# A change to a kernel

A Trainium2 kernel in Tile. Each change is traced through the code before it is run; then its result is given, and at the end why.

## The inputs

From the reference program:

~~~python
kernel_name = 'mk_xattn_seq_d2_seqx_r2_b4c051'
~~~

The reference program's inputs, by name, type and shape:

~~~text
x: float32 [4, 1024, 512]
ctx_1024: float32 [4, 64, 512]
L0_xattn_Wq_s: float32 [16, 512, 32]
L0_xattn_bq_s: float32 [16, 32]
L0_xattn_Wk_s: float32 [16, 512, 32]
L0_xattn_bk_s: float32 [16, 32]
L0_xattn_Wv_s: float32 [16, 512, 32]
L0_xattn_bv_s: float32 [16, 32]
L0_xattn_W1: float32 [512, 512]
L0_xattn_b1: float32 [512]
L0_xattn_g1: float32 [512]
L0_xattn_be1: float32 [512]
L0_xattn_Wq_c: float32 [16, 512, 32]
L0_xattn_bq_c: float32 [16, 32]
L0_xattn_Wk_c: float32 [16, 512, 32]
L0_xattn_bk_c: float32 [16, 32]
L0_xattn_Wv_c: float32 [16, 512, 32]
L0_xattn_bv_c: float32 [16, 32]
L0_xattn_W2: float32 [512, 512]
L0_xattn_b2: float32 [512]
L0_xattn_g2: float32 [512]
L0_xattn_be2: float32 [512]
L0_xattn_g3: float32 [512]
L0_xattn_be3: float32 [512]
L0_xattn_Wf1: float32 [512, 2048]
L0_xattn_bf1: float32 [2048]
L0_xattn_Wf2: float32 [2048, 512]
L0_xattn_bf2: float32 [512]
L1_xattn_Wt: float32 [512, 512]
L1_xattn_bt: float32 [512]
L1_xattn_Wv: float32 [512, 512]
L1_xattn_bv: float32 [512]
L1_xattn_Wg: float32 [512, 1024]
L1_xattn_bg: float32 [512]
L1_xattn_gamma: float32 [512]
L1_xattn_beta: float32 [512]
~~~

## The kernel

This version passes the check below. Parts that the changes do not touch are left out, as marked.

~~~python
import math
from contextlib import ExitStack
import concourse.bass as bass
import concourse.tile as tile
from concourse import mybir
from concourse._compat import with_exitstack
from concourse.masks import make_identity
F32 = mybir.dt.float32
FR = mybir.dt.float32r
AF = mybir.ActivationFunctionType
ALU = mybir.AluOpType
AX = mybir.AxisListType
PSUM = bass.MemoryType.PSUM
DRAM = bass.MemoryType.DRAM
P = 128
B, T, C, H = 4, 1024, 512, 16
DH = C // H
S = 64
FF = 4 * C
NC = C // P
NF = FF // P
TG = 512
NJ = TG // P
NG = T // TG
NT = T // P
HG = P // DH
EPS = 1e-5
QSCALE = math.sqrt(DH)
# ... lines 29 to 31 left out
Z = {'eb0': ['st', 's', 'st'], 'eb1': ['s', 'st'], 'tn': 0, 'alf': 30, 'spf': 2, 'vo': 0, 'ring': 5, 'rq': 'scalar', 'pf': 30, 'gt': 0, 'ge': ['vector', 'scalar', 'gpsimd'], 'gw': 1, 'chain': [(0, 0), (0, 1)], 'wst': 1, 'p4f': 0.75, 'sp0': 1, 'a0': 1.5, 'dv1': [1, 3, 5, 7], 'sn': 0, 'stay2': 4, 'jm': 2, 'banks': ['tp', 'tp', 'mm', 'mm'], 'tail': 'g0 S g1 D t4 t5 g2 t6 t7 g3 g4 g5 g6 g7', 'za': [0, 0, 0, 0, 0, 0, 0, 1], 'ba': [0, 0, 0, 0, 0, 1, 1, 1], 'hp': 500, 'grp': 2, 'grp0': 0, 'lag': 1, 's': 4, 'f': 0, 'st': 3, 'av': 1, 'tpm': 's', 'den': 'st', 'main': 1.0, 'ahead0': 1.5, 'ahead1': 1.5, 'phi0': 10, 'phi1': 10, 'dv': [], 'mp': 2, 'ahead_l': 1.5, 'spread': 1, 'amg': 1, 'amt': 1, 'sa1': 1, 'w2l': 0, 'a2k': 16, 'a2': 5, 'a2s': 4, 'xp': 12, 'late': [0.38, 0.25, 0.12, 0.25], 'tpl': 6, 'fill': 1.0, 'so0': 10, 'so1': 20, 'so2': 0, 'den_at': 0, 'o3': [0, 3, 1, 2], 'o9': [0, 7, 1, 6, 2, 5, 4, 3], 'o5': [0, 5, 1, 4, 2, 3], 'o7': [0, 7, 2, 1, 3, 6, 4, 5], 'val': {(0, 1): (1, 0), (1, 1): (0, 1), (2, 0): (1, 1)}, 'lat': [0.2, 1.0, 0], 'pt': 7, 'per': 1, 'den_add': 'p', 'dve': 1}
COLS = ["bq_s", "bk_s", "bv_s", "g1", "be1", "g2", "be2", "bq_c", "bk_c", "g3", "be3", "bt", "bv1", "bf1"]
COL_AT = {name: NC * i for i, name in enumerate(COLS)}
NCOLS = NC * (len(COLS) - 1) + NF
ROWS = ["b1", "b2", "bv_c", "bf2", "gamma", "beta", "bg", "bv1"]
def raw(ap):
    return ap.bitcast(F32)
@with_exitstack
def decoder_then_fusion(ctx: ExitStack, tc: tile.TileContext, x, ctxT, cols, rows,
# ... lines 41 to 53 left out
    def split(hi, lo, src, uid, lo_eng=None):
        latest["hi"] = nc.scalar.copy(hi, src).ins
        (lo_eng or nc.vector).tensor_tensor(lo, src, hi, ALU.subtract)
    def split_biased(hi, lo, src, bias):
        nc.scalar.activation(hi, src, AF.Identity, bias=bias)
        nc.vector.scalar_tensor_tensor(lo, src, bias, hi, ALU.add, ALU.subtract)
    def load_split(pool, stage, w, name, sign=1.0, eng=None, tag="stage", width=C):
        k, n = w.shape[0] // P, w.shape[1]
        hi = pool.tile([P, k, n], FR, tag=f"{name}_hi", name=f"{name}_hi")
        lo = pool.tile([P, k, n], FR, tag=f"{name}_lo", name=f"{name}_lo")
        for c in range(k):
            for m in range(0, n, C):
                st = stage.tile([P, width], F32, tag=tag, name=f"st_{name}_{c}_{m}")[:, :C]
                (eng or nc.sync).dma_start(st, chunks(w)[:, c, m : m + C])
                at = slice(m, m + C)
                nc.scalar.activation(hi[:, c, at], st, AF.Copy, scale=sign)
                if sign == 1.0:
                    nc.vector.tensor_tensor(lo[:, c, at], st, hi[:, c, at], ALU.subtract)
                else:
                    nc.vector.scalar_tensor_tensor(lo[:, c, at], st, sign, hi[:, c, at],
                                                   ALU.mult, ALU.subtract)
        return hi, lo
    def products(ps, a, b, n_terms, a_at, b_at, begun=False):
        last = n_terms - 1
        for c in range(n_terms):
            for k, (i, j) in enumerate(((0, 0), (0, 1), (1, 0))):
                nc.tensor.matmul(ps, a_at(a[i], c), b_at(b[j], c), start=not begun and c == 0 and k == 0,
                                 stop=c == last and k == 2)
    def product_steps(psum_of, a, b, a_at, b_at, width, end):
        held = {}
        def step(c):
            if c == 0:
                held["ps"] = psum_of()
            for k, (i, j) in enumerate(((0, 0), (0, 1), (1, 0))):
                nc.tensor.matmul(held["ps"], a_at(a()[i], c), b_at(b()[j], c),
                                 start=c == 0 and k == 0, stop=c == NC - 1 and k == 2)
            if c == NC - 1:
                end(held["ps"])
        per = Z["per"]
        def steps(c):
            for i in range(c, c + per):
                step(i)
        return [(3 * width * per, lambda c=c: steps(c)) for c in range(0, NC, per)]
    def run(*streams, speed=None, sooner=None):
        speed = [v for v, s in zip(speed or [1.0] * len(streams), streams) if s]
        sooner = [v for v, s in zip(sooner or [0] * len(streams), streams) if s]
        streams = [s for s in streams if s]
        left = [sum(t for t, _ in s) or 1 for s in streams]
        total, at = list(left), [0] * len(streams)
        while any(i < len(s) for i, s in zip(at, streams)):
            k = min((k for k in range(len(streams)) if at[k] < len(streams[k])),
                    key=lambda k: (1 - left[k] / total[k]) / speed[k])
            t, f = streams[k][at[k]]
            if sooner[k]:
                with tc.high_priority(offset=sooner[k]):
                    f()
            else:
                f()
            left[k] -= t
            at[k] += 1
    def behind(*engines):
        stack = ExitStack()
        for eng in engines:
            last = next(i for i in reversed(nc.cur_bb.bb.instructions) if i.engine == eng.engine)
            stack.enter_context(tc.issue_after(last))
        return stack
    ident = const.tile([P, P], F32, tag="ident", name="ident")
    make_identity(nc, ident)
    ident_r = const.tile([P, P], FR, tag="ident_r", name="ident_r")
# ... lines 123 to 128 left out
    for i, name in enumerate(("bq_s", "bq_c")):
        nc.vector.tensor_scalar(nbq[:, i * NC : (i + 1) * NC],
                                colv[:, COL_AT[name] : COL_AT[name] + NC], -1.0, None, ALU.mult)
    def col(name, c):
        at = COL_AT[name] + c
        return colv[:, at : at + 1]
    latest = {}
    def moments(src, uid):
        stats = small.tile([P, nc.vector.BN_STATS_DIM], F32, tag="stats", name=f"stats_{uid}")
        nc.vector.bn_stats(stats, src)
# ... lines 139 to 142 left out
        latest["rstd"] = nc.gpsimd.tensor_tensor(rstd, rstd, neg_half, ALU.pow).ins
        return mv[:, 0:1], rstd
    def normalise(dst, src, uid):
        mean, rstd = moments(src, uid)
        nc.vector.tensor_scalar(dst, src, mean, rstd, ALU.subtract, ALU.mult)
    groups = [(b, n) for b in range(B) for n in range(NG)]
    def dram_tiles(name, keys, shape):
# ... lines 150 to 156 stand in the diff
    inv_dram = dram_tiles("invd", groups, [H, TG])
    tiles_all = [(b, i) for b in range(B) for i in range(NT)]
    x2_dram = dram_tiles("x2", tiles_all, [P, C])
    x3_dram = dram_tiles("x3", tiles_all, [P, C])
    wm_dram = dram.tile([P, 2, NC, C], F32, tag="wm_d", name="wm_d")
    side_dram = dram.tile([3, B, C], F32, tag="side_d", name="side_d")
    gate_bias_dram = dram.tile([1, C], F32, tag="gb_d", name="gb_d")
# ... lines 164 to 166 left out
    class Stream:
# ... lines 168 to 170 left out
        def fill(self):
            while len(self.tiles) < min(len(self.sources), self.used + self.slots):
                src = self.sources[len(self.tiles)]
                t = self.pool.tile([P, C], F32, tag="chunk", name=f"chunk_{len(self.tiles)}", bufs=self.slots)
                t = t[:, : src.shape[-1]]
                getattr(nc, Z["rq"]).dma_start(t, src)
# ... lines 177 to 182 left out
    def setup_sources():
# ... lines 184 to 186 left out
        side = every(chunks(WvT), wgv, wt)
        main = every(ct, chunks(Wk_c), chunks(Wv_c))
        return [w[:, c] for c in range(NC) for w in (wt, wgt)] + every(ct) + (side + main if Z["vo"] else main + side)
    def setup(psum, rows_pool, stream):
        held = {}
# ... lines 192 to 195 left out
        def halve(pool, name, tag, c):
            if c == 0:
                held[name] = [pool.tile([P, NC, C], FR, tag=f"{tag}{k}", name=f"{name}{k}") for k in range(2)]
            hi, lo = held[name]
            stream.take(lambda src: split(hi[:, c], lo[:, c], src, f"{name}_{c}"))
        def halve_small(name, src):
            shape = [P, NC, src.shape[-1]]
            parts = [rows_pool.tile(shape, FR, tag=f"{name}{k}", name=f"{name}{k}") for k in range(2)]
            nc.vector.tensor_copy(parts[0], src)
            nc.vector.tensor_tensor(parts[1], src, parts[0], ALU.subtract)
            held[name] = parts
        def put(ps, m, bias, dst, uid):
            out_row = rows_pool.tile([P, C], F32, tag="side", name=f"side_{uid}", bufs=2)
            if bias is None:
                nc.vector.tensor_copy(out_row[:m], ps[:m])
            else:
                nc.vector.tensor_tensor(out_row[:m], ps[:m], held[bias][:m], ALU.add)
            held[f"row_{uid}"] = out_row
            nc.sync.dma_start(dst, out_row[:m])
        def across(a, m, w, bias, dst, uid):
            return product_steps(lambda: psum(f"psp_{uid}")[:m], lambda: held[a], lambda: held[w],
                                 lambda t, c: t[:, c, :], lambda t, c: t[:, c, :], C,
                                 lambda ps: put(ps, m, bias, dst, uid))
        def across_raw(a, m, bias, dst, uid):
            def step(c):
                if c == 0:
                    held["ps"] = psum(f"psp_{uid}")[:m]
                stream.take(lambda w: nc.tensor.matmul(held["ps"], held[a][:, c, :], w, start=c == 0, stop=c == NC - 1))
                if c == NC - 1:
                    put(held["ps"], m, bias, dst, uid)
            return [(4 * C, lambda c=c: step(c)) for c in range(NC)]
        def matrix(pool):
            def loads():
# ... lines 229 to 235 left out
            def pool_context(c):
                stream.take(lambda src: nc.vector.tensor_reduce(
                    held["pooled"][:, c], src.rearrange("p (b s) -> p b s", s=S), AX.X, ALU.add))
                if c == NC - 1:
                    nc.vector.tensor_scalar(held["pooled"], held["pooled"], 1.0 / S, None, ALU.mult)
            def merged(ps, o):
                parts = [rows_pool.tile([P, C], FR, tag=f"wm{k}", name=f"wm{k}_{o}") for k in range(2)]
                split(parts[0], parts[1], ps, f"wm_{o}")
                for k in range(2):
                    nc.sync.dma_start(wm_dram[:, k, o], raw(parts[k]))
            steps = [(0, lambda c=c, name=name: halve(pool, name, name, c)) for c in range(NC) for name in ("wt", "wgt")]
            steps += [(0, loads)] + [(0, lambda c=c: pool_context(c)) for c in range(NC)]
# ... lines 248 to 252 left out
        def context(pool):
            def load_context(c):
                if c == 0:
                    held["kcT"] = pool.tile([P, NC, B * S], F32, tag="kcT", name="kcT_a")
                    held["ct"] = [pool.tile([P, NC, B * S], FR, tag=f"ct{k}", name=f"ct{k}") for k in range(2)]
                hi, lo = held["ct"]
                stream.take(lambda src: split(hi[:, c], lo[:, c], src, f"ct_{c}"))
            def keys(ps, g):
                nc.vector.tensor_scalar(held["kcT"][:, g], ps, col("bk_c", g), None, ALU.add)
# ... lines 262 to 277 left out
        def vision():
            def turn():
# ... lines 280 to 286 left out
            def constant():
                ps = psum("pag0")
                for c in range(NC):
                    nc.tensor.matmul(ps[:1, :B], col("bt", c), held["vpT"][:, c, :], start=c == 0,
# ... lines 291 to 294 left out
            steps = across_raw("pooled", B, "bv1", side_dram[0], "v") + [(16, turn)]
# ... lines 296 to 298 left out
    def self_attention(ph):
        QST, KST = 3, 4
        STACK_ORDER = ["qs2", "ks0", "ks1", "qs0", "qs1", "ks2", "ks3"]
        stacks = {}
        for w in STACK_ORDER:
            stk = ph.enter_context(tc.tile_pool(name=f"stk_{w}", reuse_waits="tile", bufs=1))
            stacks[w] = stk.tile([P, HG, TG], FR, tag=w, name=w)
# ... lines 306 to 319 left out
        xp = fronts_of.enter_context(tc.tile_pool(name="xp_a", reuse_waits="tile", bufs=4))
        xnp = fronts_of.enter_context(tc.tile_pool(name="xn_a", reuse_waits="tile", bufs=1))
        qkp = fronts_of.enter_context(tc.tile_pool(name="qk_a", reuse_waits="tile", bufs=2))
        early_banks, psum_count = list(Z["eb0"]), []
        def psum(name):
            kind = early_banks[len(psum_count) % len(early_banks)]
            psum_count.append(name)
# ... lines 327 to 335 left out
        ones = cst.tile([P, DH], F32, tag="ones", name="ones")
        nc.gpsimd.memset(ones, 1.0)
        KS, KM = 3 * DH, 3 * DH + 2
        q_stacks = [stacks[f"qs{i}"] for i in range(QST)]
        k_stacks = [stacks[f"ks{i}"] for i in range(KST)]
        def ones_rows():
            with tc.issue_after(latest["rstd"]):
                for t in k_stacks:
                    nc.gpsimd.memset(raw(t[KS:KM]), 1.0)
        AHEAD = 4
        LATENCY = Z["lat"]
        xn = {}
        def front(b, n):
            uid = f"s{b}_{n}"
            hs = []
            def load(j):
                i = n * NJ + j
                t = xp.tile([P, C], F32, tag="x", name=f"x_{b}_{i}")
                nc.sync.dma_start(t, x[b, i * P : (i + 1) * P, :])
                normalise(t, t, f"{uid}_{j}")
                hs.append(t)
            def turn(c):
                if c == 0:
                    xn[b, n] = [xnp.tile([P, NC, TG], FR, tag=f"xn{n}_{k}", name=f"xn{k}_{uid}") for k in range(2)]
                parts = xn[b, n]
                tp = psum(f"tpn_{uid}_{c}")
                for j, t in enumerate(hs):
                    nc.tensor.transpose(tp[:, j * P : (j + 1) * P], t[:, c * P : (c + 1) * P], ident)
                with tc.issue_after(latest["hi"]) if c and (b, n) in Z["chain"] else ExitStack():
                    nc.scalar.activation(tp, tp, AF.Identity, bias=col("be1", c), scale=col("g1", c))
                split(parts[0][:, c, :], parts[1][:, c, :], tp, f"{uid}_{c}")
            return [(0, lambda j=j: load(j)) for j in range(NJ)], [(TG, lambda c=c: turn(c)) for c in range(NC)]
# ... lines 368 to 374 left out
        def columns(tiles, n):
            at = [j for j, tile in enumerate(tiles) if tile // NJ == n]
            if not at:
                return None
            first = tiles[at[0]] % NJ
            return slice(at[0] * P, (at[-1] + 1) * P), slice(first * P, (first + len(at)) * P)
        sources = {"k": (Wk_s, 1.0), "q": (Wq_s, -1.0), "v": (Wv_s, 1.0)}
        slices = {}
        def weight_slice(which, i, w):
            t = wp.tile([P, 2, NC, w], FR, tag=f"w{w}", name=f"w{which}_{i}", bufs=None if w == P else 1)
            if (which, i) in slices:
                nc.sync.dma_start(raw(t), slices[which, i])
                return t
            src, sign = sources[which]
# ... lines 389 to 393 left out
            nc.sync.dma_start(st, chunks(src)[:, :, i * w : (i + 1) * w])
            nc.scalar.activation(t[:, 0], st, AF.Copy, scale=sign)
            nc.vector.scalar_tensor_tensor(t[:, 1], st, sign, t[:, 0], ALU.mult, ALU.subtract)
            slices[which, i] = dram.tile([P, 2, NC, w], F32, tag=f"w{which}{i}", name=f"w{which}{i}")
            nc.sync.dma_start(slices[which, i], raw(t))
            return t
        ws = {}
        def values(b, n, half):
# ... lines 402 to 409 left out
            for j in range(NJ):
                steps += product_steps(
                    lambda j=j: psum(f"pv_{b}_{n}_{half}_{j}")[:, : C // 2],
                    lambda: xn[b, n], lambda: [ws["v"][:, 0], ws["v"][:, 1]],
# ... lines 414 to 416 left out
        def project(b, n, g):
            steps = []
            for which, to in (("k", k_dram), ("q", q_dram)):
# ... lines 420 to 422 left out
                def end(ps, which=which, to=to):
                    parts = [qkp.tile([P, TG], FR, tag=f"part{k}", name=f"{which}{k}_{b}_{n}_{g}")
                             for k in range(2)]
                    bias = col("bk_s", g) if which == "k" else nbq[:, g : g + 1]
                    split_biased(parts[0], parts[1], ps, bias)
                    moves = [(to[b, n, g], slice(0, TG), slice(0, TG))] if which == "k" else [
                        (to[b, h, g], *shared) for h, tiles in enumerate(tiles_of(b, g))
# ... lines 430 to 437 stand in the diff
                    lambda which=which: [ws[which, g][:, 0], ws[which, g][:, 1]], lambda: xn[b, n],
                    lambda a, c: a[:, c, :], lambda a, c: a[:, c, :], TG, end)
            return steps
        units = [(b, g, h, tiles) for b in range(B) for g in range(NC) for h, tiles in enumerate(tiles_of(b, g))]
        order = list(range(KST))
        k_at, k_held, q_at, v_at, v_held = {}, [None] * KST, {}, {}, set()
# ... lines 444 to 449 stand in the diff
            for m, key in enumerate(keys_of(u)):
                if key in k_held:
                    slot = k_held.index(key)
# ... lines 453 to 462 stand in the diff
            if (b, g) not in v_at:
                v_at[b, g] = vp.tile([P, NT, P], F32, tag="v", name=f"v_{b}_{g}")
            new = [key[2] for key in keys_of(u) if key not in v_held]
            v_held.update(keys_of(u))
            if new:
# ... lines 468 to 476 stand in the diff
            def begin():
                held["top"] = small.tile([P, HG, NJ, NG], F32, tag="top", name=f"top_{u}", bufs=2)
                held["least"] = small.tile([P, HG, NJ], F32, tag="least", name=f"least_{u}", bufs=2)
            def width(tile, m):
                return min(TG, (tile + 1) * P - m * TG)
            def scores(r, j, m):
                w = width(tiles[j], m)
                sc = ps_s.tile([P, TG], F32, tag="s", name=f"s_{u}_{r}_{j}_{m}")
                nc.tensor.matmul(sc[:, :w], q_at[u][:KS, r, j * P : (j + 1) * P],
                                 k_at[u, m][:KS, r, :w], start=True, stop=True)
                far = tiles[j] >= NJ
                dst = held["top"][:, r, j, m : m + 1] if far else held["least"][:, r, j : j + 1]
                if m == tiles[j] // NJ:
                    nc.vector.tensor_tensor_reduce(sc[:, :w], sc[:, :w], mask[:, TG - w :],
                                                   1.0, TOP, ALU.add, ALU.min, dst)
                else:
                    nc.vector.tensor_reduce(dst, sc, AX.X, ALU.min)
            steps = [(0, begin)]
            for r in range(HG):
# ... lines 496 to 499 left out
        def put_maxima(u, top, least):
            tiles, qs = units[u][3], q_at[u]
            far = [j for j, tile in enumerate(tiles) if tile >= NJ]
            if far:
                nc.vector.tensor_reduce(least[:, :, far[0] :], top[:, :, far[0] :], AX.X, ALU.min)
            rows = HG * NJ
            tp = ps_of[Z["tpm"]][0].tile([rows, P], F32, tag=ps_of[Z["tpm"]][1], name=f"tpm_{u}")
            nc.tensor.transpose(tp, least.rearrange("p r j -> p (r j)"), ident)
            mT = [small.tile([rows, P], FR, tag=f"mT{k}", name=f"mT{k}_{u}", bufs=1) for k in range(2)]
            nc.vector.tensor_scalar(mT[0], tp, -1.0, None, ALU.mult)
            nc.vector.scalar_tensor_tensor(mT[1], tp, -1.0, mT[0], ALU.mult, ALU.subtract)
            for k in range(2):
                nc.scalar.dma_start(raw(qs[KS + k : KS + k + 1].rearrange("p r (j q) -> p (r j) q", q=P)),
                                    raw(mT[k]))
        def attend(u):
# ... lines 515 to 519 left out
            def exps(kb, r, m):
# ... lines 521 to 527 left out
                for i in range(m):
                    nc.tensor.matmul(st[:, i], k_at[u, kb // NJ][:KM, r + i, (kb % NJ) * P : (kb % NJ + 1) * P],
                                     q_at[u][:KM, r + i, c0:], start=True, stop=True)
                for i in range(0, m, 2):
                    k = min(m, 2)
                    at = (r + i) % 2
                    nc.scalar.activation(held[kb][(r + i) // 2][:, at : at + k, c0:], st[:, i : i + k], AF.Exp,
                                         scale=-QSCALE)
                done = r + m
                for i in range(HG // 2):
# ... lines 538 to 544 left out
            def weigh_all(kbs):
                if kbs[0] == order[0]:
                    held["av"] = ps_av.tile([P, TG], F32, tag="av", name=f"av_{u}")
                    todo = [(kb, r) for kb in kbs for r in range(HG)[::-1]]
                else:
                    todo = [(kb, r) for kb in kbs[::-1] for r in range(HG)[::-1]]
                if kbs[-1] == last:
                    todo = [(kb, r) for kb in sorted(kbs, key=lambda k: k == last) for r in range(HG)[::-1]]
                def one(kb, r):
                    c0 = first_col[kb]
                    return nc.tensor.matmul(held["av"][r * DH : (r + 1) * DH, c0:],
                                            v_at[b, g][:, kb, r * DH : (r + 1) * DH],
                                            held[kb][r // 2][:, r % 2, c0:], start=kb == order[0], stop=kb == last)
                if Z["hp"]:
                    lead = todo[0]
                    first = one(*lead).ins
                    with tc.issue_after(first), tc.high_priority(offset=Z["hp"]):
                        for at in todo[1:]:
                            one(*at)
                else:
                    for at in todo:
                        one(*at)
                for kb in kbs:
                    weigh(kb)
            def weigh(kb):
                c0 = first_col[kb]
                if kb != order[0]:
                    spare = u + Z["spf"] - len(units)
                    for i, (t, p) in enumerate(zip(held[0], held[kb])):
# ... lines 574 to 581 left out
            def sums():
                den = ps_of[Z["den"]][0].tile([P, TG], F32, tag=ps_of[Z["den"]][1], name=f"den_{u}")
                for r in range(HG)[::-1]:
                    nc.tensor.matmul(den[r * DH : (r + 1) * DH, :], ones, held[0][r // 2][:, r % 2, :],
# ... lines 586 to 588 left out
                for n in range(NG):
                    if shared := columns(tiles, n):
                        nc.sync.dma_start(den_dram[b, n][g * HG : (g + 1) * HG, shared[1]], dens[::DH, shared[0]])
# ... lines 592 to 594 left out
            due = {sum(len(a) for a in groups_of[: i + 1]) - 1 + Z["lag"]: a for i, a in enumerate(groups_of)}
            steps = []
            for i in range(len(order) + Z["lag"]):
                if i < len(order):
# ... lines 599 to 601 left out
                    steps += [(m * w, lambda kb=kb, r=r, m=m: exps(kb, r, m)) for r in range(0, HG, m)]
                if i in due:
                    kbs = due[i]
                    steps.append((4 * sum(TG - first_col[kb] for kb in kbs), lambda kbs=kbs: weigh_all(kbs)))
            return steps, [(5 * TG, sums)]
        pieces = []
        fronts = {at: front(*at) for at in groups}
        for b, g, n in [(b, g, n) for b in range(B) for g in range(NC) for n in range(NG)]:
# ... lines 610 to 623 left out
            pieces.append(piece)
        def loads(u, since):
            return [(0, lambda: load_stacks(u, since))]
        run(pieces[0])
        early_banks[:] = Z["eb1"]
        load_stacks(0, 0)
        run(maxima(0), pieces[1] + loads(1, 0), speed=(Z["sp0"], 1))
        k = int(len(pieces[AHEAD]) * Z["p4f"])
        pieces[AHEAD + 1] = pieces[AHEAD][k:] + pieces[AHEAD + 1]
        pieces[AHEAD] = pieces[2] + pieces[3] + loads(2, 0) + pieces[AHEAD][:k]
        early_banks[:] = ["s"]
        current = []
        def switch(name):
            def step():
                while current:
                    current.pop().__exit__(None, None, None)
                if name:
                    current.append(tc.tile_pool(name=name, bufs=1, reuse_waits="tile"))
                    step.pool = current[-1].__enter__()
            step.tile = lambda *a, **kw: step.pool.tile(*a, **kw)
            return step
        def late_steps():
            rows_pool = ph.enter_context(tc.tile_pool(name="rows_a", bufs=1, reuse_waits="tile"))
            matrix, context, vision = setup(psum, rows_pool, stream)
            steps = []
            parts = list(zip(("matrix", "context", None), (matrix, context, vision), LATENCY))
            for name, part, wait in [parts[i] for i in ((0, 2, 1) if Z["vo"] else (0, 1, 2))]:
# ... lines 651 to 664 left out
        begun = []
        before, first_late = [], len(units) - AHEAD
        for u in range(len(units)):
# ... lines 668 to 671 left out
            ahead, begun = begun, []
            if not ahead and u + 1 < len(units):
                ahead = maxima(u + 1)
            if u and u + 2 < len(units) and Z["phi%d" % n]:
                begun = maxima(u + 2)
                k = Z["phi%d" % n]
                first = begun[: k]
                first.insert(Z["tpl"], ahead.pop())
                ahead, begun = ahead + first, begun[k:]
# ... lines 681 to 695 left out
    def cross_attention(ph):
        def pool(name, bufs=1, **kw):
            return ph.enter_context(tc.tile_pool(name=f"{name}_x", bufs=bufs, reuse_waits="tile", **kw))
        w1p, rowp, hp, wqp, xnp, wts = pool("w1"), pool("row"), pool("hp", 4), pool("wq"), pool("xn"), pool("wts")
# ... lines 700 to 710 left out
        def parts_of(name, uid, bufs=1):
# ... lines 712 to 715 left out
        def self_parts(b, n):
            uid = f"x{b}_{n}"
            flat = "h (a t) -> (h a) t"
# ... lines 719 to 724 left out
            def divide(g):
                inv = avp.tile([P, TG], F32, tag="inv", name=f"inv_{uid}_{g}")
                src = inv_dram[b, n].rearrange("(g r) t -> g r t", r=HG)
# ... lines 728 to 736 left out
        def self_end(b, n):
# ... lines 738 to 752 left out
            def turn(c):
# ... lines 754 to 756 left out
                xn = held["xn"]
# ... lines 758 to 765 left out
            loads = [(0, lambda j=j: load(j)) for j in range(NJ)]
# ... lines 767 to 772 left out
            turns = [(TG, lambda c=c: turn(c)) for c in range(NC)]
# ... lines 774 to 780 left out
        def cross(b, n):
# ... lines 782 to 785 left out
            def spread_keys():
                for r in range(HG):
                    at = slice(r * DH, (r + 1) * DH)
                    block = [t[at, :, r * S : (r + 1) * S] for t in keys]
                    nc.vector.tensor_copy(block[0], kcT[at, :, b, :])
                    nc.vector.tensor_tensor(block[1], kcT[at, :, b, :], block[0], ALU.subtract)
            def scores(j, half):
                uid = f"c{b}_{n * NJ + j}_{half}"
                sc = ps_sc.tile([P, HH, S], F32, tag="sc", name=f"sc_{uid}")
                flat = sc.rearrange("p h s -> p (h s)")
                for k in range(2):
                    g = half * 2 + k
                    products(flat[:, k * HG * S : (k + 1) * HG * S], qT, keys, 1,
# ... lines 799 to 803 left out
                if half:
                    nc.vector.tensor_scalar(top, top, QSCALE, None, ALU.mult)
                    for h in range(HH):
                        nc.scalar.activation(pr[:, h], sc[:, h], AF.Exp, scale=-QSCALE,
                                             bias=top[:, h : h + 1], accum_out=den[:, h : h + 1])
                else:
                    nc.vector.tensor_tensor(pr, sc, top.unsqueeze(2).to_broadcast([P, HH, S]), ALU.subtract)
# ... lines 811 to 816 left out
            def turn(j, half):
# ... lines 818 to 825 left out
            def weigh(j, half):
# ... lines 827 to 830 left out
                for k in range(4)[::-1]:
                    m = half * 4 + k
                    r = (m % 2) * 2 * DH
                    nc.tensor.matmul(av[r : r + 2 * DH, (m // 2) * P : (m // 2 + 1) * P],
                                     vbd[:, b, m, :], pT[:, k, :], start=True, stop=True)
                if half:
                    ca = [ptp.tile([P, NC, P], FR, tag=f"ca{k}", name=f"ca{k}_{uid}", bufs=2)
                          for k in range(2)]
                    flat = [t.rearrange("p c q -> p (c q)") for t in ca]
                    split(flat[0], flat[1], av, uid)
# ... lines 841 to 852 left out
            for k in range(len(halves) + 5):
                if k < len(halves):
                    steps.append((3 * C, lambda at=halves[k]: scores(*at)))
                if 0 <= k - 2 < len(halves):
                    steps.append((2 * C, lambda at=halves[k - 2]: turn(*at)))
                if 0 <= k - 3 < len(halves):
                    steps.append((2 * C, lambda at=halves[k - 3]: weigh(*at)))
# ... lines 860 to 862 left out
        ends = [self_end(*at) for at in groups] + [([], [], [], [])] * 3
        run(ends[0][0] + ends[0][1])
        wqc = load_split(wqp, xp, Wq_c, "wqc", sign=-1.0, eng=nc.scalar, tag="x")
        if Z["a2"] >= 3:
            run(ends[1][0])
        kcT = wts.tile([P, NC, B, S], F32, tag="kcT", name="kcT")
        nc.sync.dma_start(kcT.rearrange("p c b s -> p (c b s)"), kc_dram)
        kbd = [[wts.tile([P, NC, HG * S], FR, tag=f"kbd{k}_{i}", name=f"kbd{k}_{i}") for k in range(2)]
               for i in range(2)]
        for pair in kbd:
            for t in pair:
                nc.gpsimd.memset(raw(t), 0.0)
        vbd = wts.tile([P, B, H // 2, 2 * DH], F32, tag="vbd", name="vbd")
        nc.gpsimd.memset(vbd, 0.0)
        for b in range(B):
            for k in range(2):
                src = vc_dram[b * S : (b + 1) * S, :].rearrange("s (n r d) -> s n r d", r=2, d=DH)
                nc.sync.dma_start(vbd[k * S : (k + 1) * S, b, :, k * DH : (k + 1) * DH], src[:, :, k, :])
        gate = ExitStack()
        k = Z["a2k"]
        run(ends[1][1][:k])
        if Z["a2"] == 5:
            run(ends[1][1][k:], ends[0][2])
            if Z["gt"] == 1:
                gate = behind(*(getattr(nc, e) for e in Z["ge"]))
            run(ends[0][3])
        else:
            run(ends[0][2] + ends[0][3], ends[1][1][k:])
        if Z["gt"] == 2:
            gate = behind(*(getattr(nc, e) for e in Z["ge"]))
        w2 = []
        def load_w2():
            w2.extend(load_split(wts, xp, W2, "w2", eng=nc.scalar, tag="x"))
        if Z["gw"]:
            with gate:
                load_w2()
                run(ends[2][0])
            run(ends[1][2])
        else:
            load_w2()
            with gate:
                run(ends[2][0])
            run(ends[1][2])
        for k, at in enumerate(groups):
            later = list(ends[k + 1][3]) + ends[k + 2][2]
            for i, step in enumerate(ends[k + 3][0]):
                later.insert(2 * i, step)
            steps = cross(*at)
            if k == 0 and Z["w2l"]:
                steps.insert(Z["w2l"], (0, load_w2))
            run(steps, ends[k + 2][1] + later, speed=(1.5,1.0))
    coupling = [const.tile([P, NT], F32, tag=f"coupling_{b}", name=f"coupling_{b}") for b in range(B)]
    gate_dram = dram_tiles("gd", tiles_all, [P, C])
    def feed_forward(ph):
        def pool(name, bufs=1, **kw):
            return ph.enter_context(tc.tile_pool(name=f"{name}_f", bufs=bufs, reuse_waits="tile", **kw))
        xp, xnp, gz, t512 = pool("xp", 4), pool("xn"), pool("gz", 4), pool("t512", 2)
# ... lines 920 to 931 left out
        kept_pools = {(w, f): pool(f"wf{w}_{f}") for f in range(NF) for w in (1, 2) if f < STAY[w]}
        wp = pool("w", 2)
        kept, slices = {}, {}
        def weight(which, f):
# ... lines 936 to 938 left out
            t = (kept_pools[which, f] if stay else wp).tile([P, 2, C], FR, tag=f"wf{which}", name=f"wf{which}_{f}")
            if (which, f) in slices:
                nc.sync.dma_start(raw(t), slices[which, f])
# ... lines 942 to 947 left out
            else:
                eng.dma_start(st, Wf2[f * P : (f + 1) * P, :])
            split(t[:, 0], t[:, 1], st, f"wf{which}_{f}")
            if stay:
                kept[which, f] = t
            else:
# ... lines 954 to 959 stand in the diff
            def load(j):
                t = xp.tile([P, C], F32, tag="x", name=f"h_{uid}_{j}")
                nc.sync.dma_start(t, x2_dram[b, n * NJ + j])
                normalise(t, t, f"{uid}_{j}")
# ... lines 964 to 971 stand in the diff
                    nc.tensor.transpose(tp[:, j * P : (j + 1) * P], t[:, c * P : (c + 1) * P], ident)
                nc.scalar.activation(tp, tp, AF.Identity, bias=col("be3", c), scale=col("g3", c))
                split(xn[0][:, c, :], xn[1][:, c, :], tp, f"{uid}_{c}")
            return ([(C, lambda j=j: load(j)) for j in range(NJ)],
                    [(TG, lambda c=c: turn(c)) for c in range(NC)], held)
        ys, early = {}, []
        def at_end(b):
# ... lines 979 to 985 stand in the diff
                if n == 0:
                    rows_at["agree"] = t512.tile([P, C], F32, tag="agree", name=f"agree_{b}", bufs=1)
                    nc.sync.dma_start(rows_at["agree"], side_dram[2, b : b + 1, :].to_broadcast([P, C]))
                for j in range(NJ):
                    y = xp.tile([P, C], F32, tag="y", name=f"y_{uid}_{j}", bufs=5)
                    nc.sync.dma_start(y, x2_dram[b, n * NJ + j])
# ... lines 992 to 1002 stand in the diff
                    w[1, f] = weight(1, f).rearrange("p k (c h) -> p k c h", c=NC)
                    w[2, f] = weight(2, f)
                return [(0, load)] + product_steps(
                    lambda: bank("mm", f"ph_{uid}_{f}"),
                    lambda: [w[1, f][:, 0], w[1, f][:, 1]], lambda: xn["xn"],
                    lambda w, c: w[:, c, :], lambda t, c: t[:, c, :], TG, lambda ps: hidden(ps, f))
            def second(f):
                def step(j):
                    if f == 0:
                        acc.append(ps_acc.tile([P, C], F32, tag="acc", name=f"acc_{uid}_{j}"))
                    last = f == NF - 1
                    with tc.issue_after(done[-1]) if done else ExitStack():
                        for m, (i0, i1) in enumerate(((0, 0), (0, 1), (1, 0))):
                            mm = nc.tensor.matmul(acc[j], held[f][i0][:, j * P : (j + 1) * P], w[2, f][:, i1],
                                                  start=f == 0 and m == 0, stop=last and m == 2)
                    if last:
                        if Z["jm"] and (b, n) == groups[-1]:
                            done.append(mm.ins)
                        end(j)
                return [(3 * C, lambda j=j: step(j)) for j in range(NJ)]
            def end(j):
                i = n * NJ + j
                y = ys[b, i]
# ... lines 1026 to 1045 stand in the diff
            for c in range(NC):
                nc.tensor.transpose(tp[:, c * P : (c + 1) * P], ys[b, i][:, c * P : (c + 1) * P], ident)
            split(*xT, tp.rearrange("p (c q) -> p c q", c=NC), uid)
        def gates(b, n):
            steps = []
            for j in range(NJ):
                i, held = n * NJ + j, {}
                uid = f"o{b}_{i}"
                def turn(i=i, held=held, uid=uid):
                    held["xT"] = [t2.tile([P, NC, P], FR, tag=f"xT{k}", name=f"xT{k}_{uid}", bufs=2)
                                  for k in range(2)]
                    turned(b, i, held["xT"])
                def end(ps, i=i, uid=uid):
                    gp = t2.tile([P, C], F32, tag="gp", name=f"gp_{uid}")
                    nc.vector.tensor_tensor(gp, ps, rows_at["gb"], ALU.add)
                    nc.sync.dma_start(gate_dram[b, i], gp)
                steps += [(2 * C, turn)] + product_steps(
# ... lines 1063 to 1065 left out
        def routing(b):
# ... lines 1067 to 1079 left out
            nc.scalar.activation(rw, cp, AF.Exp, bias=top, accum_out=den)
# ... lines 1081 to 1086 left out
            for k, name in enumerate(("vision", "vgate")):
                rows_at[name] = t2.tile([P, C], F32, tag=name, name=f"{name}_{b}")
# ... lines 1089 to 1095 left out
        def fuse(b, i, gate, g, z, z_eng=None, at_once=False, sooner=0):
# ... lines 1097 to 1104 left out
            nc.vector.scalar_tensor_tensor(g, g, mean, rows_at["gamma"], ALU.subtract, ALU.mult)
# ... lines 1106 to 1110 left out
            nc.sync.dma_start(out[b, i * P : (i + 1) * P, :], g)
        def finish():
            b = B - 1
            zs = []
            for i in range(NT - NJ):
                z = gz.tile([P, C], F32, tag="z", name=f"z_o{b}_{i}")
                nc.sync.dma_start(z, x3_dram[b, i])
# ... lines 1118 to 1124 stand in the diff
            def gate(i):
                kind = ["acc"] * NJ + Z["banks"]
                ps = ps_acc.tile([P, C], F32, tag="acc", name=f"pg_o{b}_{i}") if i < NJ else bank(kind[i], f"pg_o{b}_{i}")
                nc.tensor.matmul(ps, rows_at["ones_r"], rows_at["gb_r"], start=True, stop=False)
                products(ps, xTs[i], rows_at["wm"], NC, lambda t, c: t[:, c, :], lambda w, c: w[:, c, :], begun=True)
                gs[i] = ps
            behind = ExitStack()
            for item in Z["tail"].split():
                if item in "SD":
                    behind.close()
                    behind.enter_context(tc.issue_after(spread if item == "S" else summed))
                elif item[0] == "g":
                    gate(int(item[1]))
                else:
                    i = int(item[1])
                    turned(b, i, xTs[i])
            behind.close()
            for i in range(NT):
                g = (gz if i % 2 else xp).tile([P, C], F32, tag="g" if i % 2 else "x", name=f"g_o{b}_{i}")
                fuse(b, i, gs[i], g, zs[i], nc.vector if Z["za"][i] else nc.gpsimd, Z["ba"][i], Z["sn"])
        t2 = pool("t2")
# ... lines 1146 to 1154 stand in the diff
                nc.sync.dma_start(raw(rows_at["wm"][k]), wm_dram[:, k])
            rows_at["gamma"], rows_at["beta"] = load_row(t2, "gamma"), load_row(t2, "beta")
            rows_at["a0"] = t2.tile([P, B], F32, tag="a0", name="a0")
# ... lines 1158 to 1165 stand in the diff
            low = t2.tile([1, C], FR, tag="gbl", name="gbl")
            nc.vector.tensor_copy(gb[:1], rows_at["gb"][:1])
            nc.vector.tensor_tensor(low, rows_at["gb"][:1], gb[:1], ALU.subtract)
            nc.sync.dma_start(raw(gb[1:]), raw(low))
            rows_at["ones"] = t2.tile([P, P], F32, tag="ones", name="ones_g")
            nc.gpsimd.memset(rows_at["ones"], 1.0)
        constants()
        fused = []
        for k in range(1, len(groups) + 1):
# ... lines 1175 to 1182 stand in the diff
            if k == len(groups):
# ... lines 1184 to 1192 stand in the diff
_OUT = (B, T, C)
def kernel(**inputs):
    import numpy as np
    import concourse.bacc as bacc
    from concourse.bass_utils import run_bass_kernel_spmd as run
    a = {k: np.asarray(v) for k, v in inputs.items()}
# ... lines 1199 to 1204 left out
    arrays = {
# ... lines 1206 to 1208 left out
        "rows": np.stack([by_row[k].reshape(C) for k in ROWS]),
# ... lines 1210 to 1217 left out
    args = [nc.dram_tensor(k, v.shape, mybir.dt.from_np(v.dtype), kind="ExternalInput").ap()
            for k, v in arrays.items()]
    args.append(nc.dram_tensor("out_0", _OUT, F32, kind="ExternalOutput").ap())
    with tile.TileContext(nc, schedule_with_timeline_sim=True) as tc:
        decoder_then_fusion(tc, *args)
    r = run(nc, [arrays], core_ids=[0])
    return r.results[0]["out_0"]
~~~

## The check

Each version is built for the chip and then run in the instruction-level simulator with its race detector on. The run must end, and the outputs must be finite and agree with the reference within bounds. A version can fail by a data race, a semaphore race, a deadlock, NaN or inf, wrong values, a read of memory that it has not written, or a refusal by the build. The simulator fills memory that was never written with NaN and refuses most reads of bytes that still belong to an earlier tile. Tile gives a tile its slot at its first write; tiles of one tag take their slots in the order in which the code first writes them, while other ready work may be reordered; a deadlock over slots is found when the kernel is built.

## Change 1, to the kernel above

~~~diff
--- before.py
+++ after.py
@@ -150,7 +150,7 @@
         return {k: dram.tile(shape, F32, tag=f"{name}_{'_'.join(map(str, k))}",
                              name=f"{name}_{'_'.join(map(str, k))}") for k in keys}
     q_dram, k_dram = (dram_tiles(f"{w}d", [(b, n, g) for b, n in groups for g in range(NC)],
-                                 [2 * DH, HG * TG]) for w in "qk")
+                                 [2, P, TG]) for w in "qk")
     v_dram = dram_tiles("vd", [(b,) for b in range(B)], [P, NT, C])
     av_dram = dram_tiles("avd", [(b, n, g) for b, n in groups for g in range(NC)], [P, TG])
     den_dram = dram_tiles("dend", groups, [H, TG])
@@ -430,8 +430,7 @@
                         if (shared := columns(tiles, n))]
                     for dram_tile, at, src in moves:
                         for k in range(2):
-                            dst = dram_tile[k * DH : (k + 1) * DH].rearrange("d (r t) -> r d t", t=TG)
-                            nc.sync.dma_start(dst[:, :, at], raw(parts[k])[:, src])
+                            nc.sync.dma_start(dram_tile[k][:, at], raw(parts[k])[:, src])
                 steps.append((0, load))
                 steps += product_steps(
                     lambda which=which: psum(f"p{which}_{b}_{n}_{g}"),
@@ -444,6 +443,9 @@
         def keys_of(u):
             b, g, _, tiles = units[u]
             return [(b, g, m) for m in range(tiles[-1] // NJ + 1)]
+        def pile(stack, src, parts):
+            for i, k in enumerate(parts):
+                nc.sync.dma_start(raw(stack)[i * DH : (i + 1) * DH], src[k].rearrange("(r d) t -> d r t", d=DH))
         def load_stacks(u, since):
             b, g, h, _ = units[u]
             used = {k for w in range(since, u + 1) for k in keys_of(w)}
@@ -453,10 +455,7 @@
                 else:
                     slot = next(i for i in order if k_held[i] not in used)
                     k_held[slot] = key
-                    stack, src = raw(k_stacks[slot]), k_dram[b, m, g]
-                    flat = stack.rearrange("p r t -> p (r t)")
-                    nc.sync.dma_start(flat[DH : 3 * DH], src)
-                    nc.sync.dma_start(flat[:DH], src[:DH])
+                    pile(k_stacks[slot], k_dram[b, m, g], (0, 0, 1))
                 order.remove(slot)
                 order.append(slot)
                 k_at[u, m] = k_stacks[slot]
@@ -468,9 +467,7 @@
                 kbs = slice(new[0] * NJ, (new[-1] + 1) * NJ)
                 nc.sync.dma_start(v_at[b, g][:, kbs], v_dram[b,][:, kbs, g * P : (g + 1) * P])
             q_at[u] = q_stacks[u % len(q_stacks)]
-            flat = raw(q_at[u]).rearrange("p r t -> p (r t)")
-            nc.sync.dma_start(flat[: 2 * DH], q_dram[b, h, g])
-            nc.sync.dma_start(flat[2 * DH : 3 * DH], q_dram[b, h, g][:DH])
+            pile(q_at[u], q_dram[b, h, g], (0, 1, 0))
         def maxima(u):
             tiles = units[u][3]
             held = {}
@@ -954,6 +951,9 @@
                 slices[which, f] = dram.tile([P, 2, C], F32, tag=f"wf{which}d{f}", name=f"wf{which}d{f}")
                 nc.sync.dma_start(slices[which, f], raw(t))
             return t
+        def input_parts(n, name):
+            pool, tag = ((xnp, "xn"), (t2, "late"))[n]
+            return [pool.tile([P, NC, TG], FR, tag=f"{tag}{k}", name=f"{name}{k}") for k in range(2)]
         def front(b, n):
             uid = f"f{b}_{n}"
             hs, held = [], {}
@@ -964,8 +964,7 @@
                 hs.append(t)
             def turn(c):
                 if c == 0:
-                    held["xn"] = [xnp.tile([P, NC, TG], FR, tag=f"xn{k}", name=f"xn{k}_{uid}")
-                                  for k in range(2)]
+                    held["xn"] = input_parts(n, f"xn_{uid}_")
                 xn = held["xn"]
                 tp = psum_tp(f"tpn_{uid}_{c}")
                 for j, t in enumerate(hs):
@@ -979,7 +978,7 @@
             return b == B - 1
         def kept_tiles(b):
             return range(NT - NJ, NT) if at_end(b) else ()
-        def feed(b, n, xn, turns):
+        def feed(b, n, xn):
             uid = f"f{b}_{n}"
             held, w, acc, done = {}, {}, [], []
             def begin():
@@ -992,11 +991,9 @@
                     nc.gpsimd.tensor_tensor(y, y, bf2, ALU.add)
                     ys[b, n * NJ + j] = y
             def hidden(ps, f):
-                h = t512.tile([P, TG], F32, tag="hT", name=f"hT_{uid}_{f}")
-                nc.scalar.activation(h, ps, AF.Relu, bias=col("bf1", f))
+                nc.scalar.activation(ps, ps, AF.Relu, bias=col("bf1", f))
                 parts = [t512.tile([P, TG], FR, tag=f"hs{i}", name=f"hs{i}_{uid}_{f}") for i in range(2)]
-                nc.vector.tensor_copy(parts[0], h)
-                nc.vector.tensor_tensor(parts[1], h, parts[0], ALU.subtract)
+                split(parts[0], parts[1], ps, f"h_{uid}_{f}")
                 held[f] = parts
             def first(f):
                 def load():
@@ -1026,20 +1023,22 @@
                 nc.vector.tensor_tensor(y, acc[j], y, ALU.add)
                 if i not in kept_tiles(b):
                     nc.sync.dma_start(x3_dram[b, i], y)
-                junk = t512.tile([P, C], F32, tag="hT", name=f"junk_{uid}_{j}")
+                junk = t512.tile([P, C], F32, tag="junk", name=f"junk_{uid}_{j}")
                 nc.vector.tensor_tensor_reduce(junk, y, rows_at["agree"], 1.0, 0.0, ALU.mult, ALU.add,
                                                coupling[b][:, i : i + 1])
-            steps = [(0, begin)]
-            together = NF - (Z["jm"] if (b, n) == groups[-1] else 0)
-            for f in range(NF + 1):
-                if f < NF:
-                    steps += first(f)
-                if f == NF + Z["tn"]:
-                    steps += turns
-                if 0 < f <= together:
-                    steps += second(f - 1)
-            late = [second(f) for f in range(together, NF)]
-            return steps + [step for j in range(NJ) for step in [l[j] for l in late]]
+            def others(turns, ahead):
+                steps = [(0, begin)]
+                together = NF - (Z["jm"] if (b, n) == groups[-1] else 0)
+                turn_at = dict(zip(range(NF - NC - 1, NF - 1), turns))
+                for f in range(1, NF + 1):
+                    steps += first(f) if f < NF else ahead
+                    if f in turn_at:
+                        steps.append(turn_at[f])
+                    if f <= together:
+                        steps += second(f - 1)
+                late = [second(f) for f in range(together, NF)]
+                return steps + [step for j in range(NJ) for step in [l[j] for l in late]]
+            return first(0), others
         def turned(b, i, xT):
             uid = f"o{b}_{i}"
             tp = bank("mm" if i in kept_tiles(b) else "tp", f"tp_{uid}")
@@ -1118,7 +1117,7 @@
                 zs.append(z)
             zs += [ys[b, i] for i in range(NT - NJ, NT)]
             spread, summed = routing(b)
-            late = [xnp.tile([P, NC, TG], FR, tag=f"xn{k}", name=f"xTl{k}") for k in range(2)]
+            late = input_parts(1, "xTl")
             at = [slice(j * P, (j + 1) * P) for j in range(NJ)]
             xTs = [[t[:, :, s] for t in early] for s in at] + [[t[:, :, s] for t in late] for s in at]
             gs = {}
@@ -1146,9 +1145,11 @@
         bf2 = load_row(t2, "bf2")
         loads, turns, xn = front(*groups[0])
         run(loads + turns)
-        loads, turns, xn_next = front(*groups[1])
-        run(feed(*groups[0], xn, turns), loads)
-        xn = xn_next
+        begun, others = feed(*groups[0], xn)
+        loads, turns, xn = front(*groups[1])
+        ahead, others_next = feed(*groups[1], xn)
+        run(begun + others(turns, ahead), loads)
+        others = others_next
         def constants():
             rows_at["wm"] = [t2.tile([P, NC, C], FR, tag=f"wm{k}", name=f"wm{k}") for k in range(2)]
             for k in range(2):
@@ -1158,8 +1159,6 @@
             nc.sync.dma_start(rows_at["a0"], agree0_dram.to_broadcast([P, B]))
             rows_at["gb"] = t2.tile([P, C], F32, tag="gb", name="gb")
             nc.sync.dma_start(rows_at["gb"], gate_bias_dram.to_broadcast([P, C]))
-            for k in range(2):
-                early.append(t2.tile([P, NC, TG], FR, tag=f"early{k}", name=f"early{k}"))
             rows_at["ones_r"] = t2.tile([2, P], FR, tag="ones_r", name="ones_r")
             nc.gpsimd.memset(raw(rows_at["ones_r"]), 1.0)
             gb = rows_at["gb_r"] = t2.tile([2, C], FR, tag="gbr", name="gbr")
@@ -1175,8 +1174,9 @@
             b, n = groups[k - 1]
             side = gates(b, n)
             if k == len(groups) - 1:
-                side = [(2 * C, lambda i=i: turned(b, i, [t[:, :, i * P : (i + 1) * P] for t in early]))
-                        for i in range(NJ)]
+                side = [(0, lambda: early.extend(input_parts(0, "xTe")))]
+                side += [(2 * C, lambda i=i: turned(b, i, [t[:, :, i * P : (i + 1) * P] for t in early]))
+                         for i in range(NJ)]
             if n == NG - 1 and k < len(groups):
                 side.append((C, lambda b=b: routing(b)))
                 fused = [(2 * C, lambda b=b, i=i: fuse(b, i, *fetch(b, i))) for i in range(NT)]
@@ -1184,9 +1184,12 @@
                 finish()
                 break
             held_over, now, fused = ([], fused[:3], fused[3:]) if n == NG - 1 else (fused, [], [])
-            loads, turns, xn_next = front(*groups[k + 1]) if k + 1 < len(groups) else ([], [], None)
-            run(feed(*groups[k], xn, turns), held_over + loads + side + now, speed=(1.0, 1.3))
-            xn = xn_next
+            loads, turns, ahead, others_next = [], [], [], None
+            if k + 1 < len(groups):
+                loads, turns, xn = front(*groups[k + 1])
+                ahead, others_next = feed(*groups[k + 1], xn)
+            run(others(turns, ahead), held_over + loads + side + now, speed=(1.0, 1.3))
+            others = others_next
     for phase in (self_attention, cross_attention, feed_forward):
         with ExitStack() as ph:
             phase(ph)
~~~

### Trace

1. Hunks in order.
- `q_dram`, `k_dram`: tile shape `[2*DH, HG*TG]` becomes `[2, P, TG]`.
- `project`'s `end`: the store becomes `dram_tile[k][:, at]`.
- New `pile`: three DMAs into partitions `i*DH` of a stack; both `load_stacks` sites use it.
- New `input_parts(n, name)`: tags `xn0/1` in `xnp`, or `late0/1` in `t2`.
- `front.turn` takes its tiles from it.
- `feed` loses `turns`, and returns `first(0), others`.
- `hidden`: ReLU in place in PSUM, then `split`; tag `hT` goes.
- `junk` gets its own tag in `t512`.
- `others`: turns move to f = 11..14, and `ahead` goes to f = 16.
- `finish`: `late` comes from `input_parts(1, ...)`; `early` leaves `constants` and comes from `input_parts(0, ...)`.
- Driver: the first run and the loop over k are rewritten.

2. Layout of the q/k scratch. DH = 32, HG = 4, TG = 512: the old tile is 64 x 2048, the new one 2 x 128 x 512, both 131072 elements. `parts[k]` has partition p = r*32 + d. The old store viewed its rows as `r d t`; the new one writes row p of plane k directly, and `"(r d) t -> d r t", d=DH` reads it back as [32, 4, 512], matching `raw(stack)[i*32:(i+1)*32]`. Does the order of parts survive? Old keys were hi in [0:32], hi, lo in [32:96], so (0, 0, 1). Old queries were hi, lo, hi, so (0, 1, 0). The products remain hi·hi, hi·lo and lo·hi. The partition is in dim 0 of the SBUF side, which is what the Trainium skill's DMA page demands. Rows 96 and 97 of the stacks are not touched by `pile`. This place holds.

3. `hidden`. `nc.scalar.activation(ps, ps, ...)` reads and writes fp32 PSUM on ScalarE, legal by the Trainium skill's PSUM page. `split` then copies `ps` to the FR tile and subtracts on VectorE with one PSUM input and one SBUF input; the limit is one PSUM tensor input. The in-place ReLU, copy and subtract share one tile, and Tile orders those accesses by tile history. Closed.

4. Space. Each `[P, NC, TG]` part is 4*512*4 = 8192 bytes per partition. `t2` gains `late0/1` (16 KiB) and loses `early0/1` (16 KiB). `hT` becomes `junk` at the same size and `bufs`. No growth.

5. Slots of `xn` and `late`, bufs 1 each. Group j uses set j % 2. While group k's `others` run, the turns write the set of group k+1, last used by group k-1, whose `first(15)` was traced in the preceding run. For k = 7, `early` takes `xn0/1` after group 6's `first(15)`. In `finish`, `late` takes `late0/1` after group 7's `first(15)`. Every earlier reader comes earlier in the code, so no tenant waits on a later one.

6. `ahead`. `first(0)` of the next group is at f = 16, after the turns at f = 11, 12, 13, 14, and reads `xn["xn"]` lazily, so the key exists by then. `begin` of a group comes first in its `others`, before its `second(0)` and `end`. Nothing fails here.

7. Does each turn find its four input tiles? `turn(c)` does `for j, t in enumerate(hs)` and transposes into `tp[:, j*P:(j+1)*P]`; `hs` grows only by `hs.append(t)` inside `load(j)`. The loads sit in the second stream of `run`, so which comes first is decided by `run` in Python, not by a semaphore. In the old code the turns came at `f == NF + Z["tn"]`, that is f = 16, near the end of stream one. They are now at f = 11 to 14.

8. First run: `run(begun + others(turns, ahead), loads)`, with no speed, so 1.0 each. Stream two is four loads of C = 512, total 2048; its progress is 0, 0.25, 0.5, 0.75 before loads 0, 1, 2, 3. `run` takes the stream of least progress, and stream one on a tie. Load 3 is therefore traced only when stream one's progress exceeds 0.75.

9. Stream one's costs. `first(f)` is 4 * 3*512 = 6144, `second(f)` is 4 * 3*512 = 6144, and a turn is 512. Total: `begun` 6144, `first(1..15)` 15 * 6144, `ahead` 6144, sixteen seconds 16 * 6144 (group 0 is not the last, so `together` is 16), turns 2048. That is 33 * 6144 + 2048 = 204800.

10. Progress before turn 0, at f = 11: `begun`, `first(1..11)` and `second(0..9)`, that is 1 + 11 + 10 = 22 blocks, 135168, or 0.66. Loads 0, 1 and 2 are traced by then (0, 0.25, 0.5 all passed); load 3 is not. `hs` has 3 tiles. Turn 1 at f = 12 stands at 135168 + 512 + 2*6144 = 147968, or 0.7225: still 3. Turn 2 at f = 13 stands at 160768, or 0.785: load 3 has been traced, and `hs` has 4.

11. Consequence in turn 0. Three transposes write `tp[:, 0:384]`. The next line, `nc.scalar.activation(tp, tp, AF.Identity, bias=..., scale=...)`, reads all of `tp`, 512 columns by its use with four 128-column blocks. Columns 384:512 of that tile have no writer before the read. The `psum_tp` slots have previously held other tiles, among them group 0's four turns with full 512 columns, so the bytes are an earlier tile's or unwritten. Engine timing cannot alter this, because the fourth transpose is never emitted for c = 0 and c = 1.

12. Later runs, briefly. k = 2: `loads` leads stream two, 2048 of about 34304 at speed 1.3, long before 0.66. k = 3: `held_over` is five fuses, 5120, then the loads, ending near 7168 of 35840, or 0.2, also early. k = 1 has no held-over work. k = 7 has no turns. Only the first run is short of a tile.

13. Weighing. The layout, slots, space and PSUM operands hold. The certain fault is the first run, where turns 0 and 1 of group (0, 1) read a quarter of a PSUM tile that nothing in it wrote. Since the simulator refuses bytes of an earlier tile, the forecast is a refused read, ahead of NaN or wrong values reaching the output.

Verdict before the run: it reads memory that it has not written, or goes out of bounds (chance of passing: 4 in 100).

### Result

The version read memory that it had not written, or went out of bounds.

~~~text
RuntimeError: Attempt to read data for psum tensor tpn_f0_1_0_16692 (id: 1957) accessed memory that's potentially conflicting with
  - tpn_f0_0_2_16154 (line 924, id: 1939)
~~~

## Trying a fix

Steps 10 and 11 found it: `tpn_f0_1_0_16692` is turn 0 of group (0, 1), and `tpn_f0_0_2_16154`, from line 924, is the earlier tile whose bytes its activation reaches. All four `loads` must be traced before turn 0; draining them beside `begun` guarantees that, whatever the costs.

~~~diff
--- before.py
+++ after.py
@@ -1149,5 +1149,6 @@
         loads, turns, xn = front(*groups[1])
         ahead, others_next = feed(*groups[1], xn)
-        run(begun + others(turns, ahead), loads)
+        run(begun, loads)
+        run(others(turns, ahead))
         others = others_next
         def constants():
~~~

`run` returns only when both streams are exhausted, so `hs` holds four tiles before `others` begins, and every turn writes 512 columns. The four `x` slots were last read by group 0's turns, already traced, and no tile is added. The remaining risk is a later fault that the refused read hid, in the gates, the fusion or `finish`; the slot orders of `late`, `hs` and the streamed weights follow the code, so passing is likely. Chance of passing: 88 in 100.

The patched version passed the check.

The pass confirms that the refused read is gone and that the check finds nothing further; the patched version was not run on a chip. The patch cures the fault: every turn now finds four tiles in `hs`. It gives up spreading the loads of group (0, 1) in the trace over about the first three quarters of the first run, keeping them beside `begun`. The try's sentence on who last read the four `x` slots was not checked against the staging tile `st` of `weight`, whose allocation is in left-out lines. The other hunks passed together, and none was tested alone.

## Why change 1 failed

The rule comes from the code: `turn(c)` transposes only the tiles that `load` has appended to `hs` by then, while the activation after it takes all of `tp`, so a missing tile becomes a missing write rather than a wait. The refusal comes from the message.

Before the change the turns stood at f = 16, at 190464 of 198656, about 0.96, after all loads.

A chip would meet the fault as wrong values: turns 0 and 1 would feed stale PSUM values to the last 128 tokens of that group (not run).

The trace in hindsight. The forecast of a refused read was right, and steps 7 to 11 decided it; the counts of steps 8 to 10 recompute, as do step 12's 34304 and 35840 if the product steps of `gates` have width `C`, which stands in left-out lines. Step 11 left the old tenant open, as the body of `psum_tp` is not printed; the message names one of the group 0 turns that the step suggested. The layout, slot and operand changes of steps 2 to 5 remain in the patched version, so its pass agrees with them in the simulator.

To carry over. When steps of one interleaved stream consume a Python list that steps of another fill, and a change moves either or alters their costs or speeds, check that every producer step is traced before the first consumer: compare each stream's progress divided by its speed at that point, or run the producers to their end first.
